# A change to a kernel

A Trainium2 kernel in raw Bass. Each change is traced through the code before it is run; then its result is given, and at the end why.

## The inputs

From the reference program:

~~~python
kernel_name = 'mk_gnn_resnorm_d2_gnn_r32_878d0b'
~~~

The reference program's inputs, by name, type and shape:

~~~text
x: float32 [3125, 64]
src: int32 [103125]
dst: int32 [103125]
edge_attr_32: float32 [103125, 32]
L0_gnn_W1n: float32 [64, 128]
L0_gnn_b1n: float32 [128]
L0_gnn_W2n: float32 [128, 64]
L0_gnn_b2n: float32 [64]
L0_gnn_W1e: float32 [32, 64]
L0_gnn_b1e: float32 [64]
L0_gnn_W2e: float32 [64, 64]
L0_gnn_b2e: float32 [64]
L0_gnn_res_w: float32 [1]
L0_gnn_dp_scale: float32 [1]
L0_gnn_gamma: float32 [64]
L0_gnn_beta: float32 [64]
L1_gnn_W: float32 [64, 128]
L1_gnn_b: float32 [64]
~~~

## The kernel

This version passes the check below. Parts that the changes do not touch are left out, as marked.

~~~python
from contextlib import ExitStack
import concourse.bass as bass
from concourse import mybir
F32 = mybir.dt.float32
F16 = mybir.dt.float16
BF16 = mybir.dt.bfloat16
U32 = mybir.dt.uint32
I32 = mybir.dt.int32
ALU = mybir.AluOpType
ACT = mybir.ActivationFunctionType
AX_X = mybir.AxisListType.X
P = 128
EPS = 1e-5
SLOPE = 0.1
TILES = 4
GROUP = TILES * P
SLOTS = 2
RING = 4
SPAN = 20
WARM = 6
TABLE_PARTS = 4
WINDOW = 448
PAD_DST = 1 << 14
MAX_COUNT = 256
PARTS = 3
def up(n, m):
    return -(-n // m)
def wait_from(eng, sem, count):
    if not isinstance(count, int) or count > 0:
        eng.wait_ge(sem, count)
def gnn_kernel(nc, n_edges, x_nat, x_t, src_cols, dst_rows, dst_cols, ea_t, W1n, b1n, W2n, b2n, W1e, b1e, W2e, b2e,
               res_w, dp_scale, gamma, beta, W1_t, b1, out):
    N, D = out.shape
    H = W1n.shape[1]
    FE = W1e.shape[0]
    HE = W1e.shape[1]
    BLKS = up(N, P)
    NP = BLKS * P
    GROUPS = src_cols.shape[1] // TILES
    ITERS = GROUPS // SLOTS
    LAST = up(n_edges, P) - (GROUPS - 1) * TILES
    LOOPS = GROUPS // RING - 1
    NWIN = up(N, WINDOW)
    MC = D + 1
    KEYS = BLKS * SPAN
    CB = 4
    CH = up(BLKS, CB)
    CHUNKS = [(CB * c, min(CB, BLKS - CB * c)) for c in range(CH)]
    BATCH = 5
    NBATCH = BLKS // BATCH
    PIECES = [(BATCH * n, BATCH) for n in range(NBATCH - 1)] + [(BLKS - BATCH, BATCH - 1), (BLKS - 1, 1)]
    LO, KEY, REL = range(3)
    FIRST_NODES = (CH + 1) // 2 * CB * P
    assert 0 < LAST <= TILES and CH == 7 and NBATCH * BATCH == BLKS and KEYS <= 512 and NWIN * WINDOW <= NP
    with ExitStack() as ctx:
        def sem(name):
            return ctx.enter_context(nc.semaphore(name))
        def alloc(scope):
            return lambda name, shape, dt=F32: scope.enter_context(nc.sbuf_tensor(name, shape, dt))
        xt_table = nc.dram_tensor("xt_table", [NP, D], F32, kind="Internal")
        hw_table = nc.dram_tensor("hw_table", [NP, D], F32, kind="Internal")
        base_dram = nc.dram_tensor("base_dram", [1, GROUPS], F32, kind="Internal")
        span_dram = nc.dram_tensor("span_dram", [1, GROUPS], F32, kind="Internal")
        sb = alloc(ctx)
        w1e_bd = sb("w1e_bd", [P, 2, P])
        w2e_bd = sb("w2e_bd", [P, P])
        b2e_rows = sb("b2e_rows", [PARTS, TILES, D], BF16)
        ones_row = sb("ones_row", [PARTS, P], BF16)
        ones_col = sb("ones_col", [P, 1])
        b1e_sb = sb("b1e_sb", [P, 1])
        b1e_up = sb("b1e_up", [P, 1])
        b1e_lo = sb("b1e_lo", [P, 1])
        b2n_bc = sb("b2n_bc", [P, D])
        gam_bc = sb("gam_bc", [P, D])
        bet_bc = sb("bet_bc", [P, D])
        b1_bc = sb("b1_bc", [P, D])
        rw_bc = sb("rw_bc", [P, 2])
        scl = sb("scl", [P, 1])
        wab = sb("wab", [D, 2, D])
        ident = sb("ident", [P, P])
        eps_sb = sb("eps_sb", [P, 1])
        iota_k = sb("iota_k", [P, 512], F16)
        iota_s = sb("iota_s", [P, SPAN])
        flags = sb("flags", [P, 2], I32)
        zero_col = sb("zero_col", [P, 1])
        unused = sb("unused", [P, 1])
        aggT = sb("aggT", [MC, NP])
        early = ExitStack()
        eb = alloc(early)
        xT = eb("xT", [D, NP])
        hidT = eb("hidT", [H, NP])
        xt_sb = eb("xt_sb", [P, BLKS, D])
        rows_i = eb("rows_i", [ITERS, SLOTS, GROUP], I32)
        rows_f = eb("rows_f", [ITERS, SLOTS, GROUP])
        w1n_sb = eb("w1n_sb", [D, H])
        w2n_sb = eb("w2n_sb", [H, D])
        b1n_sb = eb("b1n_sb", [H, 1])
        b1n_lo = eb("b1n_lo", [H, 1])
        dst_i = eb("dst_i", [P, GROUPS * TILES], I32)
        low = eb("low", [ITERS, SLOTS])
        high = eb("high", [ITERS, SLOTS])
        base_bc = eb("base_bc", [P, GROUPS])
        span_bc = eb("span_bc", [P, GROUPS])
        widest = eb("widest", [P, 1])
        b2e_sb = eb("b2e_sb", [PARTS, TILES, D])
        b2e_hi = eb("b2e_hi", [PARTS, TILES, D], BF16)
        b2e_mid = eb("b2e_mid", [PARTS, TILES, D], BF16)
        b2e_lo = eb("b2e_lo", [PARTS, TILES, D], BF16)
        hi_i = eb("hi_i", [P, GROUPS * TILES], I32)
        lo_i = eb("lo_i", [P, GROUPS * TILES], I32)
        g_src = eb("g_src", [P, GROUPS * TILES], I32)
        g_dst = eb("g_dst", [P, GROUPS * TILES])
        g_dst_i = eb("g_dst_i", [P, GROUPS * TILES], I32)
        g_iota = eb("g_iota", [P, WINDOW])
        g_key = eb("g_key", [P, SLOTS, TILES])
        g_rel = eb("g_rel", [P, 2, TILES])
        g_oh = eb("g_oh", [P, 2, TILES, WINDOW])
        g_idx = eb("g_idx", [P, RING, TILES], I32)
        g_xg = eb("g_xg", [P, RING, TILES, D])
        g_msg = eb("g_msg", [P, SLOTS, TILES, MC])
        early.close()
        A = sb("A", [P, BLKS, NP], BF16)
        EARLY_BLKS = 9
        ACT_BLKS = 2
        MLP_BLKS = 2 * NP * 4 // (NP * 2)
        ROW_BLKS = (2 * NP * 4 + BLKS * D * 4 + 2 * SLOTS * GROUP * 4) // (NP * 2)
        assert 4 * (2 * NP + BLKS * D + 2 * SLOTS * GROUP + 3 * GROUPS * TILES + 2 * GROUPS + H + D + 10 * D + 16) <= EARLY_BLKS * NP * 2
        loop = ExitStack()
        lb = alloc(loop)
# ... lines 130 to 153 left out
        X_FIRST = BATCH * (GROUPS * TILES // (BATCH * D))
        ps = ctx.enter_context(nc.psum_tensor("ps", [P, 8, 512], F32))
# ... lines 156 to 161 left out
        EARLY_PAIRS = 4
        NEAR_BANKS = (0, 1, 6, 7, 2, 3, 4, 5)
# ... lines 164 to 239 left out
        heavy_counted = sem("heavy_counted")
        near_done = sem("near_done")
        near_used = sem("near_used")
        out_ready = sem("out_ready")
        out_written = sem("out_written")
        block = ctx.enter_context(nc.Block())
        def row(ap, nb=BATCH):
            return ap.rearrange("p (a d) -> p a d", a=1).to_broadcast([P, nb, D])
        def a_words(b0, b1):
            return A[:, b0:b1, :].rearrange("p b n -> p (b n)").bitcast(U32)
        CONSTS = 16 * 9
        REST = 16 * 7
        def steps(eng, step):
            for g in range(RING):
                step(g, g, 0)
            with eng.Fori(1, LOOPS) as i:
                for j in range(RING):
                    step(RING * i + j, j, i)
            for g in range(RING * LOOPS, GROUPS):
                step(g, g % RING, g // RING)
        def exists(g):
            return not isinstance(g, int) or g < GROUPS
        def tiles_of(g):
            return LAST if isinstance(g, int) and g == GROUPS - 1 else TILES
        def row_of(v, n):
            return v.rearrange("(a d) -> a d", a=1).to_broadcast([P, n])
        def natural(table):
            return table[:, :].rearrange("(b p) d -> p b d", p=P)
        def lin_of():
            return ps[:, 4:6, :].rearrange("p a n -> p (a n)")[:, 0:BATCH * 2 * D].rearrange("p (b h d) -> p b h d", h=2, d=D)
        def x1t_of():
            return ps[0:D, 2:4, :].rearrange("p a n -> p (a n)")[:, 0:BATCH * P].rearrange("p (b n) -> p b n", n=P)
        def near_of(b):
            half = (b % 2) * 256
            return ps[:, NEAR_BANKS[b // 2 % len(NEAR_BANKS)], half:half + PARTS * D]
        def blocks_of(pair):
            return range(2 * pair, min(2 * pair + 2, BLKS))
        def x1_of(n):
            return x1_sb[:, n * BATCH:(n + 1) * BATCH, :] if 0 <= n < NBATCH else None
        def back_of(n):
            return ps_t[n % 2][:, 0:BATCH * MC].rearrange("p (b c) -> p b c", c=MC)
# ... lines 281 to 312 left out
            def load_ahead(g, j, turn):
                if exists(g + RING):
                    sp.wait_ge(h_done, g + 1)
                    sp.dma_start(ea[:, j, :], ea_t[:, bass.ds((g + RING) * P, P)]).then_inc(ea_landed[j], 16)
# ... lines 317 to 331 left out
        def gather_group(table, index, rows, landed, g, j):
            for k in range(tiles_of(g)):
                nc.gpsimd.indirect_dma_start(
                    out=rows[:, j, k, :], out_offset=None, in_=table[:, :],
                    in_offset=bass.IndirectOffsetOnAxis(ap=index[:, j, k:k + 1], axis=0)).then_inc(landed[j], 16)
        @block.gpsimd
        def _(pool):
            links = [0]
            def pool_link(ins):
                links[0] += 1
                ins.then_inc(pool_chain, 1)
                pool.wait_ge(pool_chain, links[0])
# ... lines 344 to 353 left out
            def gather(g, j, turn):
                pool.wait_ge(idx_ready, g + 1)
                wait_from(pool, msgs_done, g - RING + 1)
                pool.sem_inc(slot_turns, 1)
                gather_group(xt_table, idx, xg, gathered, g, j)
            steps(pool, gather)
# ... lines 360 to 373 left out
            with pool.If(fast == 0):
                pool.wait_ge(g_table_written, 16)
                def g_gather(g, j, turn):
                    pool.wait_ge(g_idx_ready, g + 1)
                    wait_from(pool, g_msgs, g - RING + 1)
                    pool.sem_inc(slot_turns, 1)
                    gather_group(hw_table, g_idx, g_xg, g_gathered, g, j)
                steps(pool, g_gather)
        @block.scalar
        def _(act):
            def clear(words):
                nc.scalar.activation(words.bitcast(F32), zero_col[:, 0:1].to_broadcast([P, words.shape[1]]), ACT.Copy).then_inc(a_zero, 1)
# ... lines 386 to 388 left out
            act.wait_ge(bias_ready, 1)
            def write_table(first, last):
                b0, b1 = CHUNKS[first][0], sum(CHUNKS[last])
                act.wait_ge(node_sum, last + 1)
                act.dma_start(natural(xt_table)[:, b0:b1, :], xt_sb[:, b0:b1, :]).then_inc(table_written, 16)
            for c, (b0, nb) in enumerate(CHUNKS):
                act.wait_ge(node_h, c + 1)
                nc.scalar.activation(hidT[:, b0 * P:(b0 + nb) * P], ps[:, c, 0:nb * P], ACT.Identity, bias=b1n_lo[:, 0:1],
                                     scale=SLOPE).then_inc(node_lo, 1)
                if c >= 4 and c % 2 == 0:
                    write_table(c - 4, c - 3)
            write_table(CH - 3, CH - 2)
            write_table(CH - 1, CH - 1)
            act.wait_ge(src_loaded, 16)
            act.wait_ge(bias_ready, 3)
            def copy_idx(g, j, turn):
                wait_from(act, gathered[j], 16 * TILES * turn)
                nc.scalar.copy(idx[:, j, :], src_sb[:, bass.ds(g * TILES, TILES)]).then_inc(idx_ready, 1)
            def copy_keys(g, s):
                wait_from(act, oh_done, g - 1)
                nc.scalar.copy(keyf[:, s, :], keys[:, bass.ds(g * 3 * TILES, 3 * TILES)]).then_inc(keyf_ready, 1)
            def g_copy_key(layer, g, s):
                wait_from(act, g_rel_done[layer], NWIN * (g - 1))
                nc.scalar.copy(g_key[:, s, :], g_dst[:, bass.ds(g * TILES, TILES)]).then_inc(g_key_ready[layer], 1)
            def g_load(layer):
                act.dma_start(g_src[:, :], src_cols).then_inc(g_loaded[layer], 16)
                act.dma_start(g_dst_i[:, :], dst_cols).then_inc(g_loaded[layer], 16)
            def leaky(g, s):
                act.wait_ge(h_done, g + 1)
                wait_from(act, et_done, g - 1)
                z = ps_h[s].rearrange("p (a e) -> p a e", a=2)
                nc.scalar.activation(hT[:, s, 0, :, :], z, ACT.Relu, bias=b1e_up[:, 0:1], scale=1.0 - SLOPE)
                nc.scalar.activation(hT[:, s, 1, :, :], z, ACT.Identity, bias=b1e_lo[:, 0:1],
                                     scale=SLOPE).then_inc(leaky_done, 1)
            for j in range(RING):
                copy_idx(j, j, 0)
            act.wait_ge(node_mm, CH)
            act.wait_ge(node_act, CH)
            clear(a_words(0, MLP_BLKS))
            act.wait_ge(flag_made, 1)
            fast0 = nc.scalar.value_load(flags[0:1, 0:1], min_val=0, max_val=1)
            with act.If(fast0 == 1):
                for g in range(SLOTS):
                    copy_keys(g, g)
                    leaky(g, g)
                act.wait_ge(table_written, 16 * TABLE_PARTS)
                act.wait_ge(span_found, 2)
                clear(a_words(MLP_BLKS, ROW_BLKS))
                def ahead(g, j, turn):
                    if exists(g + RING):
                        copy_idx(g + RING, j, turn + 1)
                    if exists(g + SLOTS):
                        copy_keys(g + SLOTS, j % SLOTS)
                        leaky(g + SLOTS, j % SLOTS)
                steps(act, ahead)
            with act.Else():
                act.wait_ge(a_zero, 3)
                g_load(0)
                act.wait_ge(g_ready[0], 1)
                def g_ahead(g, j, turn):
                    g_copy_key(0, g, j % SLOTS)
                    leaky(g, j % SLOTS)
                    if exists(g + RING):
                        copy_idx(g + RING, j, turn + 1)
                steps(act, g_ahead)
            def squares(count, which, y, nb=BATCH):
                act.wait_ge(summed, count)
                nc.scalar.activation(sq[:, which, 0:nb, :], y, ACT.Square).then_inc(squared, 1)
            def roots(count, which, nb=BATCH):
                act.wait_ge(stat_ready, count)
                nc.scalar.activation(stat[:, which, 2, 0:nb], stat[:, which, 1, 0:nb], ACT.Sqrt, bias=eps_sb[:, 0:1],
                                     scale=1.0 / D).then_inc(root, 1)
            def x1_transposed(n):
                act.wait_ge(x1t_done, n + 1)
                wait_from(act, lin_done, n)
                nc.scalar.copy(x1T[:, :, :], x1t_of()).then_inc(x1t_copied, 1)
            def part_one(n):
                act.wait_ge(lin_done, n + 1)
                nc.scalar.copy(parts[:, n * BATCH:(n + 1) * BATCH, 0, :], lin_of()[:, :, 1, :]).then_inc(part_hi, 1)
            def part_two(n):
                act.wait_ge(part_res, n + 1)
                nc.scalar.copy(parts[:, n * BATCH:(n + 1) * BATCH, 1, :], res[:, :, :]).then_inc(part_mid, 1)
                nc.scalar.copy(x1_of(n), lin_of()[:, :, 0, :]).then_inc(root_added, 1)
            nc.scalar.activation(unused[:, :], eps_sb[:, :], ACT.Sqrt)
            for n in range(NBATCH + 2):
                first, second, last = n < NBATCH, 1 <= n <= NBATCH, n >= 2
                count = (n if n < 1 else 2 * n - 1)
                rows, before = x1_of(n), x1_of(n - 1)
                if first:
                    squares(count + 1, 0, rows)
                if second:
                    squares(count + first + 1, 1, before)
                if first:
                    roots(count + 1, 0)
                if last:
                    part_one(n - 2)
                if second:
                    roots(count + first + 1, 1)
                if last:
                    part_two(n - 2)
                if second:
                    x1_transposed(n - 1)
            act.wait_ge(flag_made, 2)
            fast1 = nc.scalar.value_load(flags[0:1, 1:2], min_val=0, max_val=1)
            with act.If(fast1 == 0):
                g_load(1)
                act.wait_ge(g_table, 1)
                act.dma_start(natural(hw_table), x_sb[:, :, :]).then_inc(g_table_written, 16)
                act.wait_ge(g_ready[1], 1)
                def g_copies(g, j, turn):
                    wait_from(act, g_gathered[j], 16 * TILES * turn)
                    nc.scalar.copy(g_idx[:, j, :], g_src[:, bass.ds(g * TILES, TILES)]).then_inc(g_idx_ready, 1)
                    g_copy_key(1, g, j % SLOTS)
                steps(act, g_copies)
            for n, (b0, nb) in enumerate(PIECES):
                squares(2 * NBATCH + n + 1, 0, x_sb[:, b0:b0 + nb, :], nb)
                roots(2 * NBATCH + n + 1, 0, nb)
        @block.tensor
        def _(pe):
            pe.wait_ge(zeroed, 1)
            ones = msg[:, :, :, :].rearrange("p s k c -> p (s k c)")
            for _ in range(WARM):
                nc.tensor.matmul(ps[:, 7, 0:2 * P], ones[:, 0:P], ones[:, 0:2 * P], start=True, stop=True)
            def node_hidden(c):
                b0, nb = CHUNKS[c]
                nc.tensor.matmul(ps[:, c, 0:nb * P], w1n_sb[:, :], xT[:, b0 * P:(b0 + nb) * P], start=True,
                                 stop=True).then_inc(node_h, 1)
            def node_rows(c):
                b0, nb = CHUNKS[c]
                pe.wait_ge(node_act, c + 1)
                for t in range(nb):
                    mm = nc.tensor.matmul(ps[:, c, t * D:(t + 1) * D], hidT[:, (b0 + t) * P:(b0 + t + 1) * P], w2n_sb[:, :],
                                          start=True, stop=True)
                mm.then_inc(node_mm, 1)
            pe.wait_ge(first_loaded, 16 * 3)
            for c in range(CH + 2):
                if c == 2:
                    pe.wait_ge(second_loaded, 16 * 3)
                if c < CH:
                    node_hidden(c)
                if c >= 2:
                    node_rows(c - 2)
            pe.wait_ge(node_sum, CH)
            pe.wait_ge(consts, CONSTS)
            pe.wait_ge(zeroed, 1)
            pe.wait_ge(bias_ready, 4)
            def hidden(g, j, turn):
                sl = j % SLOTS
                pe.wait_ge(ea_landed[j], 16 * (turn + 1))
                wait_from(pe, leaky_done, g - 1)
                for a in range(2):
                    mm = nc.tensor.matmul(ps_h[sl][:, a * P:(a + 1) * P], w1e_bd[:, a, :], ea[:, j, :], start=True, stop=True)
                mm.then_inc(h_done, 1)
            def edge_rows(g, sl):
                wait_from(pe, msgs_done, g - 1)
                nc.tensor.matmul(ps_e[sl], ones_row[:, :], b2e_rows[:, :, :].rearrange("a k d -> a (k d)"), start=True, stop=False)
                pe.wait_ge(leaky_done, g + 1)
                for a in range(2):
                    for part in range(2):
                        mm = nc.tensor.matmul(ps_e[sl][:, a * P:(a + 1) * P], hT[:, sl, part, a, :], w2e_bd[:, :],
                                              start=False, stop=(a == 1 and part == 1))
                mm.then_inc(et_done, 1)
            def adjacency(g, sl):
                pe.wait_ge(oh_done, g + 1)
                wait_from(pe, a_added, g - 1)
                for k in range(TILES):
                    mm = nc.tensor.matmul(ps_a[sl], oh_lo[:, sl, k, :], oh_key[:, sl, k, :], start=(k == 0), stop=(k == TILES - 1))
                mm.then_inc(a_done, 1)
            def sums(g, sl):
                pe.wait_ge(msgs_done, g + 1)
                wait_from(pe, s_added, g - 1)
                for k in range(TILES):
                    mm = nc.tensor.matmul(ps_s[sl], msg[:, sl, k, :], oh_rel[:, sl, k, :], start=(k == 0), stop=(k == TILES - 1))
                mm.then_inc(s_done, 1)
            def g_windows(layer, rows, ready, g, sl):
                pe.wait_ge(ready, g + 1)
                for w in range(NWIN):
                    n = NWIN * g + w
                    b = (NWIN * sl + w) % 2
                    pe.wait_ge(g_oh_done[layer], n + 1)
                    wait_from(pe, g_added[layer], n - 1)
                    for k in range(TILES):
                        mm = nc.tensor.matmul(ps_w[b], rows[:, sl, k, :], g_oh[:, b, k, :], start=(k == 0), stop=(k == TILES - 1))
                    mm.then_inc(g_win_done[layer], 1)
            pe.wait_ge(flag_made, 1)
            fast0 = nc.tensor.value_load(flags[0:1, 0:1], min_val=0, max_val=1)
            with pe.If(fast0 == 1):
                hidden(0, 0, 0)
                hidden(1, 1, 0)
                edge_rows(0, 0)
                adjacency(0, 0)
                def step(g, j, turn):
                    sl, nx = j % SLOTS, (j + 1) % SLOTS
                    if exists(g + 1):
                        edge_rows(g + 1, nx)
                    sums(g, sl)
                    if exists(g + 1):
                        adjacency(g + 1, nx)
                    if exists(g + 2):
                        hidden(g + 2, (j + 2) % RING, turn + (j + 2) // RING)
                steps(pe, step)
            with pe.Else():
                def g_step(g, j, turn):
                    hidden(g, j, turn)
                    edge_rows(g, j % SLOTS)
                    g_windows(0, msg, msgs_done, g, j % SLOTS)
                steps(pe, g_step)
            def back(n, done, used):
                if n >= 2:
                    pe.wait_ge(used, n - 1)
                for t in range(BATCH):
                    b = n * BATCH + t
                    mm = nc.tensor.transpose(ps_t[n % 2][:, t * MC:(t + 1) * MC], aggT[:, b * P:(b + 1) * P], ident[0:MC, 0:MC])
                mm.then_inc(done, 1)
            def linear(n):
                pe.wait_ge(x1_ready, n + 1)
                wait_from(pe, x1t_copied, n)
                for t in range(BATCH):
                    mm = nc.tensor.transpose(x1t_of()[:, t, :], x1_sb[:, n * BATCH + t, :], ident[:, :])
                mm.then_inc(x1t_done, 1)
                pe.wait_ge(x1t_copied, n + 1)
                wait_from(pe, root_added, n)
                wait_from(pe, part_res, n)
                for t in range(BATCH):
                    mm = nc.tensor.matmul(lin_of()[:, t, :, :], x1T[:, t, :], wab[:, :, :], start=True, stop=True)
                mm.then_inc(lin_done, 1)
            pe.wait_ge(idents, 2)
            pe.wait_ge(root_weights, 1)
            pe.wait_ge(sums_done, 1)
            for n in range(3):
                back(n, back_done, back_used)
            def neighbours(pair, h0, h1):
                for b in blocks_of(pair):
                    for hb in range(h0, h1):
                        mm = nc.tensor.matmul(near_of(b), A[:, hb, b * P:(b + 1) * P], parts[:, hb, :, :].rearrange("p s d -> p (s d)"),
                                              start=(hb == 0 and b == 2 * pair), stop=(hb == BLKS - 1 and b == blocks_of(pair)[-1]))
                return mm
            def rows(counts):
                for n in range(NBATCH):
                    if n == NBATCH - 2:
                        pe.wait_ge(heavy_found, NBATCH)
                        pe.wait_ge(x1t_copied, n)
                        nc.tensor.matmul(ps[0:1, 3, 256:256 + BLKS], ones_col[:, :], heavy[:, :], start=True,
                                         stop=True).then_inc(heavy_counted, 1)
                    linear(n)
                    if n + 3 < NBATCH:
                        back(n + 3, back_done, back_used)
                    if counts and n:
                        pe.wait_ge(parts_ready, n)
                        for pair in range(2):
                            neighbours(pair, (n - 1) * BATCH, n * BATCH)
                    if counts and n == NBATCH - 2:
                        pe.wait_ge(back_used, NBATCH)
                        for pair in range(2, EARLY_PAIRS):
                            neighbours(pair, 0, (n - 1) * BATCH)
                    if counts and n == NBATCH - 1:
                        for pair in range(2, EARLY_PAIRS):
                            neighbours(pair, (n - 2) * BATCH, n * BATCH)
                        pe.wait_ge(parts_ready, NBATCH)
                        for pair in range(EARLY_PAIRS):
                            neighbours(pair, n * BATCH, BLKS).then_inc(near_done, 1)
            fast0 = nc.tensor.value_load(flags[0:1, 0:1], min_val=0, max_val=1)
            with pe.If(fast0 == 1):
                rows(True)
            with pe.Else():
                rows(False)
            pe.wait_ge(root_added, NBATCH)
            pe.wait_ge(flag_made, 2)
            fast1 = nc.tensor.value_load(flags[0:1, 1:2], min_val=0, max_val=1)
            with pe.If(fast1 == 1):
                for pair in range(EARLY_PAIRS, up(BLKS, 2)):
                    wait_from(pe, near_used, 2 * (pair - len(NEAR_BANKS) + 1))
                    neighbours(pair, 0, BLKS).then_inc(near_done, 1)
            with pe.Else():
                def g_step(g, j, turn):
                    g_windows(1, g_msg, g_msgs, g, j % SLOTS)
                steps(pe, g_step)
                pe.wait_ge(g_added[1], NWIN * GROUPS)
                for n in range(NBATCH):
                    back(n, g_back, g_back_used)
        @block.vector
        def _(dve):
            links = [0]
            def link(ins):
                links[0] += 1
                ins.then_inc(chain, 1)
                dve.wait_ge(chain, links[0])
            nc.vector.memset(w1e_bd[:, :, :], 0.0)
            nc.vector.memset(w2e_bd[:, :], 0.0)
            nc.vector.memset(ones_row[:, :], 1.0)
            nc.vector.memset(ones_col[:, :], 1.0)
            nc.vector.memset(zero_col[:, :], 0.0)
            nc.vector.memset(msg[:, :, :, :], 1.0)
            nc.vector.memset(eps_sb[:, :], EPS).then_inc(zeroed, 1)
            nc.vector.memset(aggT[:, :], 0.0)
            dve.wait_ge(rows_loaded, 16)
            nc.vector.tensor_reduce(low[:, :], rows_i[:, :, :], AX_X, ALU.min).then_inc(span_found, 1)
            link(nc.vector.scalar_tensor_tensor(out=rows_f[:, :, :], in0=rows_i[:, :, :], scalar=float(PAD_DST), in1=rows_i[:, :, :],
                                                op0=ALU.is_lt, op1=ALU.mult))
            dve.wait_ge(first_loaded, 16 * 3)
            nc.vector.tensor_scalar(b1n_lo[:, :], b1n_sb[:, :], SLOPE, None, ALU.mult).then_inc(bias_ready, 1)
            nc.vector.tensor_reduce(high[:, :], rows_f[:, :, :], AX_X, ALU.max).then_inc(span_found, 1)
            def node_leaky(c):
                b0, nb = CHUNKS[c]
                h = hidT[:, b0 * P:(b0 + nb) * P]
                dve.wait_ge(node_lo, c + 1)
                nc.vector.scalar_tensor_tensor(out=h, in0=ps[:, c, 0:nb * P], scalar=b1n_sb[:, 0:1], in1=h, op0=ALU.add,
                                               op1=ALU.max).then_inc(node_act, 1)
            def node_bias(c):
                b0, nb = CHUNKS[c]
                dve.wait_ge(node_mm, c + 1)
                nc.vector.tensor_tensor(xt_sb[:, b0:b0 + nb, :], ps[:, c, 0:nb * D].rearrange("p (b d) -> p b d", d=D),
                                        row(b2n_bc[:, :], nb), ALU.add).then_inc(node_sum, 1)
            for c in range(CH + 2):
                if c < CH:
                    node_leaky(c)
                if c == 2:
                    dve.wait_ge(second_loaded, 16 * 3)
                if c >= 2:
                    node_bias(c - 2)
            dve.wait_ge(src_loaded, 16)
            nc.vector.tensor_scalar(hi_i[:, :], src_sb[:, :], 7, None, ALU.arith_shift_right)
            link(nc.vector.tensor_scalar(lo_i[:, :], src_sb[:, :], P - 1, None, ALU.bitwise_and))
            kv = keys[:, :].rearrange("p (g c k) -> p g c k", c=3, k=TILES)
            tiles = "p (g k) -> p g k"
            nc.vector.tensor_copy(kv[:, :, LO, :], lo_i[:, :].rearrange(tiles, k=TILES))
            dve.wait_ge(consts, CONSTS)
            nc.vector.tensor_scalar(b1e_lo[:, :], b1e_sb[:, :], SLOPE, None, ALU.mult).then_inc(bias_ready, 1)
            nc.vector.tensor_scalar(b1e_up[:, :], b1e_sb[:, :], 1.0 - SLOPE, None, ALU.mult).then_inc(bias_ready, 1)
            dve.wait_ge(idents, 2)
            link(nc.vector.tensor_copy(b2e_hi[:, :, :], b2e_sb[:, :, :]))
            link(nc.vector.tensor_tensor(b2e_sb[:, :, :], b2e_sb[:, :, :], b2e_hi[:, :, :], ALU.subtract))
            link(nc.vector.tensor_copy(b2e_mid[:, :, :], b2e_sb[:, :, :]))
            link(nc.vector.tensor_tensor(b2e_lo[:, :, :], b2e_sb[:, :, :], b2e_mid[:, :, :], ALU.subtract))
            link(nc.vector.tensor_scalar(b2e_rows[:, :, :], b2e_hi[:, :, :], ident[0:PARTS, 0:1], None, ALU.mult))
            link(nc.vector.scalar_tensor_tensor(out=b2e_rows[:, :, :], in0=b2e_mid[:, :, :], scalar=ident[0:PARTS, 1:2],
                                                in1=b2e_rows[:, :, :], op0=ALU.mult, op1=ALU.add))
            nc.vector.scalar_tensor_tensor(out=b2e_rows[:, :, :], in0=b2e_lo[:, :, :], scalar=ident[0:PARTS, 2:3],
                                           in1=b2e_rows[:, :, :], op0=ALU.mult, op1=ALU.add).then_inc(bias_ready, 1)
            dve.wait_ge(dst_loaded, 16)
            dve.wait_ge(span_back, 32)
            link(nc.vector.tensor_tensor(kv[:, :, REL, :], dst_i[:, :].rearrange(tiles, k=TILES),
                                         base_bc[:, :].rearrange("p (g a) -> p g a", a=1).to_broadcast([P, GROUPS, TILES]), ALU.subtract))
            nc.vector.scalar_tensor_tensor(out=kv[:, :, KEY, :], in0=hi_i[:, :].rearrange(tiles, k=TILES), scalar=float(SPAN),
                                           in1=kv[:, :, REL, :], op0=ALU.mult, op1=ALU.add)
            nc.vector.tensor_copy(base_i[:, :], base_bc[0:1, :])
            link(nc.vector.tensor_tensor(span_bc[:, :], span_bc[:, :], base_bc[:, :], ALU.subtract))
            link(nc.vector.tensor_reduce(widest[:, :], span_bc[:, :], AX_X, ALU.max))
            link(nc.vector.tensor_scalar(flags[:, 0:1], widest[:, :], float(SPAN), None, ALU.is_lt))
            dve.wait_ge(iotas, 2)
            nc.vector.sem_inc(flag_made, 1)
            def messages(g, j, turn):
                sl = j % SLOTS
                dve.wait_ge(et_done, g + 1)
                dve.wait_ge(gathered[j], 16 * TILES * turn + 16 * tiles_of(g))
                if fast:
                    wait_from(dve, s_done, g - 1)
                else:
                    wait_from(dve, g_win_done[0], NWIN * (g - 1))
                nc.vector.tensor_tensor(msg[:, sl, :, 0:D], ps_e[sl].rearrange("p (k d) -> p k d", d=D), xg[:, j, :, :],
                                        ALU.mult).then_inc(msgs_done, 1)
            def one_hots(g, sl):
                dve.wait_ge(keyf_ready, g + 1)
                wait_from(dve, a_done, g - 1)
                wait_from(dve, s_done, g - 1)
                kf = keyf[:, sl, :].rearrange("p (c k) -> p c k", c=3)
                for k in range(TILES):
                    nc.vector.tensor_scalar(oh_lo[:, sl, k, :], iota_k[:, 0:P], kf[:, LO, k:k + 1], None, ALU.is_equal)
                    nc.vector.tensor_scalar(oh_key[:, sl, k, :], iota_k[:, 0:KEYS], kf[:, KEY, k:k + 1], None, ALU.is_equal)
                nc.vector.tensor_tensor(oh_rel[:, sl, :, :], iota_s[:, :].rearrange("p (a s) -> p a s", a=1).to_broadcast([P, TILES, SPAN]),
                                        kf[:, REL, :].rearrange("p (k a) -> p k a", a=1).to_broadcast([P, TILES, SPAN]),
                                        ALU.is_equal).then_inc(oh_done, 1)
            def add_windows(g, sl):
                base = dve.value_load(base_i[0:1, bass.ds(g, 1)], min_val=0, max_val=N - 1)
                dve.wait_ge(a_done, g + 1)
                wait_from(dve, a_added, g)
                win = A[:, :, bass.ds(base, SPAN)]
                nc.vector.tensor_tensor(win, ps_a[sl].rearrange("p (b s) -> p b s", s=SPAN), win, ALU.add).then_inc(a_added, 1)
                dve.wait_ge(s_done, g + 1)
                wait_from(dve, s_added, g)
                seg = aggT[:, bass.ds(base, SPAN)]
                nc.vector.tensor_tensor(seg, ps_s[sl], seg, ALU.add).then_inc(s_added, 1)
# ... lines 771 to 785 left out
            def g_setup(layer):
                dve.wait_ge(g_loaded[layer], 32)
                nc.vector.tensor_copy(g_iota[:, :], iota_k[:, 0:WINDOW])
                nc.vector.tensor_copy(g_dst[:, :], g_dst_i[:, :]).then_inc(g_ready[layer], 1)
# ... lines 790 to 794 left out
                def step(g, j, turn):
                    messages(g, j, turn)
                    if exists(g + 1):
                        one_hots(g + 1, (j + 1) % SLOTS)
                    if isinstance(g, int) and g == 0:
                        dve.wait_ge(a_zero, 5)
                    add_windows(g, j % SLOTS)
# ... lines 802 to 804 left out
            with dve.Else():
                fast = False
                g_setup(0)
                def g_step(g, j, turn):
                    messages(g, j, turn)
                    g_window_sums(0, g, j % SLOTS)
                steps(dve, g_step)
                dve.wait_ge(g_added[0], NWIN * GROUPS)
            nc.vector.sem_inc(sums_done, 1)
            def col(ap, nb=BATCH):
                return ap.rearrange("p (b a) -> p b a", a=1).to_broadcast([P, nb, D])
            def mark(ins):
                links[0] += 1
                ins.then_inc(chain, 1)
                return links[0]
            norms = [0]
            def norm_sum(y, which, ready, nb=BATCH):
                dve.wait_ge(chain, ready)
                return mark(nc.vector.tensor_reduce(stat[:, which, 0, 0:nb], y, AX_X, ALU.add))
            def norm_centre(y, which, ready, nb=BATCH):
                dve.wait_ge(chain, ready)
                norms[0] += 1
                nc.vector.scalar_tensor_tensor(out=y, in0=col(stat[:, which, 0, 0:nb], nb), scalar=-1.0 / D, in1=y,
                                               op0=ALU.mult, op1=ALU.add).then_inc(summed, 1)
                return norms[0]
            def norm_spread(which, norm, nb=BATCH):
                dve.wait_ge(squared, norm)
                nc.vector.tensor_reduce(stat[:, which, 1, 0:nb], sq[:, which, 0:nb, :], AX_X, ALU.add).then_inc(stat_ready, 1)
            def norm_inverse(which, norm, nb=BATCH):
                dve.wait_ge(root, norm)
                return mark(nc.vector.reciprocal(stat[:, which, 3, 0:nb], stat[:, which, 2, 0:nb]))
            def norm_scale(y, which, ready, nb=BATCH):
                dve.wait_ge(chain, ready)
                return nc.vector.tensor_tensor(y, y, col(stat[:, which, 3, 0:nb], nb), ALU.mult)
            def residual(n):
                b0 = n * BATCH
                v = back_of(n)
                deg = v[:, :, D:MC]
                rd = rdeg[:, b0:b0 + BATCH].rearrange("p (b a) -> p b a", a=1)
                dve.wait_ge(back_done, n + 1)
                nc.vector.tensor_scalar(heavy[:, b0:b0 + BATCH].rearrange("p (b a) -> p b a", a=1), deg, float(MAX_COUNT), None,
                                        ALU.is_gt).then_inc(heavy_found, 1)
                clamped = mark(nc.vector.tensor_scalar(rd, deg, 1.0, None, ALU.max))
                dve.wait_ge(x_first_back, 16)
                if b0 + BATCH > X_FIRST:
                    dve.wait_ge(x_back, 16)
                y = mark(nc.vector.scalar_tensor_tensor(out=x1_sb[:, b0:b0 + BATCH, :], in0=v[:, :, 0:D], scalar=scl[:, 0:1],
                                                        in1=x_sb[:, b0:b0 + BATCH, :], op0=ALU.mult, op1=ALU.add))
                dve.wait_ge(chain, clamped)
                nc.vector.reciprocal(rd, rd).then_inc(back_used, 1)
                return y
            def part_rest(n):
                dve.wait_ge(part_hi, n + 1)
                wait_from(dve, parts_ready, n)
                nc.vector.tensor_tensor(res[:, :, :], lin_of()[:, :, 1, :], parts[:, n * BATCH:(n + 1) * BATCH, 0, :],
                                        ALU.subtract).then_inc(part_res, 1)
            def part_last(n):
                dve.wait_ge(part_mid, n + 1)
                nc.vector.tensor_tensor(parts[:, n * BATCH:(n + 1) * BATCH, 2, :], res[:, :, :],
                                        parts[:, n * BATCH:(n + 1) * BATCH, 1, :], ALU.subtract).then_inc(parts_ready, 1)
            dve.wait_ge(rest_loaded, REST)
            nc.vector.tensor_tensor(wab[:, 0, :], wab[:, 0, :], ident[0:D, 0:D], ALU.add).then_inc(root_weights, 1)
            link(nc.vector.tensor_tensor(scl[:, :], rw_bc[:, 0:1], rw_bc[:, 1:2], ALU.mult))
            for n in range(NBATCH + 2):
                first, second, last = n < NBATCH, 1 <= n <= NBATCH, n >= 2
                rows, before = x1_of(n), x1_of(n - 1)
                if first:
                    added = residual(n)
                    sum0 = norm_sum(rows, 0, added)
                if second:
                    dve.wait_ge(rows_mixed, n)
                    sum1 = norm_sum(before, 1, links[0])
                if first:
                    norm0 = norm_centre(rows, 0, sum0)
                if second:
                    norm1 = norm_centre(before, 1, sum1)
                if first:
                    norm_spread(0, norm0)
                    norm_scale(rows, 0, norm_inverse(0, norm0)).then_inc(normed, 1)
                if second:
                    norm_spread(1, norm1)
                if n == NBATCH - 1:
                    dve.wait_ge(heavy_counted, 1)
                    link(nc.vector.tensor_reduce(n_heavy[:, :], ps[0:1, 3, 256:256 + BLKS], AX_X, ALU.add))
                    link(nc.vector.scalar_tensor_tensor(out=flags[0:1, 1:2], in0=n_heavy[:, :], scalar=0.0, in1=flags[0:1, 0:1],
                                                        op0=ALU.is_equal, op1=ALU.mult))
                    nc.vector.sem_inc(flag_made, 1)
                if last:
                    part_rest(n - 2)
                if second:
                    norm_scale(before, 1, norm_inverse(1, norm1)).then_inc(x1_ready, 1)
                if last:
                    part_last(n - 2)
            dve.wait_ge(bias_added, NBATCH)
            def finish(b0, nb, ready):
                y = x_sb[:, b0:b0 + nb, :]
                norm = norm_centre(y, 0, norm_sum(y, 0, ready, nb), nb)
                norm_spread(0, norm, nb)
                norm_scale(y, 0, norm_inverse(0, norm, nb), nb).then_inc(out_ready, 1)
            fast1 = dve.value_load(flags[0:1, 1:2], min_val=0, max_val=1)
            links_before, norms_before = links[0], norms[0]
            with dve.If(fast1 == 1):
                for b0, nb in PIECES:
                    for b in range(b0, b0 + nb):
                        dve.wait_ge(near_done, b // 2 + 1)
                        reduced = mark(nc.vector.tensor_reduce(x_sb[:, b, :], near_of(b).rearrange("p (s d) -> p d s", d=D),
                                                               AX_X, ALU.add))
                        dve.wait_ge(chain, reduced)
                        nc.vector.sem_inc(near_used, 1)
                        meant = mark(nc.vector.scalar_tensor_tensor(out=x_sb[:, b, :], in0=x_sb[:, b, :], scalar=rdeg[:, b:b + 1],
                                                                    in1=x1_sb[:, b, :], op0=ALU.mult, op1=ALU.add))
                    finish(b0, nb, meant)
            with dve.Else():
                links[0], norms[0] = links_before, norms_before
                link(nc.vector.tensor_tensor(x_sb[:, :, :], parts[:, :, 0, :], parts[:, :, 1, :], ALU.add))
                link(nc.vector.tensor_tensor(x_sb[:, :, :], x_sb[:, :, :], parts[:, :, 2, :], ALU.add))
                nc.vector.sem_inc(g_table, 1)
                nc.vector.memset(g_msg[:, :, :, :], 1.0)
                link(nc.vector.memset(aggT[:, :], 0.0))
                g_setup(1)
                def rows_passed(g, j, turn):
                    dve.wait_ge(g_gathered[j], 16 * TILES * turn + 16 * tiles_of(g))
                    wait_from(dve, g_win_done[1], NWIN * (g - 1))
                    nc.vector.tensor_copy(g_msg[:, j % SLOTS, :, 0:D], g_xg[:, j, :, :]).then_inc(g_msgs, 1)
                    g_window_sums(1, g, j % SLOTS)
                steps(dve, rows_passed)
                for n in range(NBATCH):
                    dve.wait_ge(g_back, n + 1)
                    link(nc.vector.tensor_tensor(x_sb[:, n * BATCH:(n + 1) * BATCH, :], back_of(n)[:, :, 0:D],
                                                 col(rdeg[:, n * BATCH:(n + 1) * BATCH]), ALU.mult))
                    nc.vector.sem_inc(g_back_used, 1)
                link(nc.vector.tensor_tensor(x_sb[:, :, :], x_sb[:, :, :], x1_sb[:, :, :], ALU.add))
                for b0, nb in PIECES:
                    finish(b0, nb, links[0])
def kernel(x, src, dst, edge_attr_32, L0_gnn_W1n, L0_gnn_b1n, L0_gnn_W2n, L0_gnn_b2n, L0_gnn_W1e, L0_gnn_b1e,
           L0_gnn_W2e, L0_gnn_b2e, L0_gnn_res_w, L0_gnn_dp_scale, L0_gnn_gamma, L0_gnn_beta, L1_gnn_W, L1_gnn_b):
    import numpy as np
    import concourse.bacc as bacc
    from concourse import mybir as _mybir
    from concourse.bass_utils import run_bass_kernel_spmd
    x, src, dst, edges = (np.asarray(a) for a in (x, src, dst, edge_attr_32))
    N, D = x.shape
    E, FE = edges.shape
    n_pad = up(N, P) * P
    groups = up(up(E, GROUP), SLOTS) * SLOTS
    e_pad = groups * GROUP
    x_pad = np.zeros((n_pad, D), x.dtype)
    x_pad[:N] = x
    src_pad = np.zeros(e_pad, src.dtype)
    src_pad[:E] = src
    dst_pad = np.full(e_pad, PAD_DST, dst.dtype)
    dst_pad[:E] = dst
    ea_pad = np.zeros((e_pad, FE), edges.dtype)
    ea_pad[:E] = edges
    ea_t = np.ascontiguousarray(ea_pad.reshape(groups, TILES, P, FE).transpose(1, 3, 0, 2).reshape(TILES * FE, groups * P))
    arrays = {
        "x_nat": x_pad, "x_t": np.ascontiguousarray(x_pad.T),
        "src_cols": np.ascontiguousarray(src_pad.reshape(-1, P).T),
        "dst_rows": dst_pad.reshape(-1, SLOTS * GROUP),
        "dst_cols": np.ascontiguousarray(dst_pad.reshape(-1, P).T),
        "ea_t": ea_t,
        "W1n": L0_gnn_W1n, "b1n": L0_gnn_b1n, "W2n": L0_gnn_W2n, "b2n": L0_gnn_b2n,
        "W1e": L0_gnn_W1e, "b1e": L0_gnn_b1e, "W2e": L0_gnn_W2e, "b2e": L0_gnn_b2e,
        "res_w": L0_gnn_res_w, "dp_scale": L0_gnn_dp_scale, "gamma": L0_gnn_gamma, "beta": L0_gnn_beta,
        "W1_t": np.ascontiguousarray(np.asarray(L1_gnn_W).T), "b1": L1_gnn_b,
    }
    arrays = {k: np.ascontiguousarray(v) for k, v in arrays.items()}
    nc = bacc.Bacc("TRN2", target_bir_lowering=False, num_devices=1)
    args = [nc.dram_tensor(k, a.shape, _mybir.dt.from_np(a.dtype), kind="ExternalInput").ap() for k, a in arrays.items()]
    args.append(nc.dram_tensor("out", (N, D), F32, kind="ExternalOutput").ap())
    gnn_kernel(nc, E, *args)
    r = run_bass_kernel_spmd(nc, [arrays], core_ids=[0])
    return r.results[0]["out"]
~~~

## The check

Each version is built for the chip and then run in the instruction-level simulator with its race detector on. The run must end, and the outputs must be finite and agree with the reference within bounds. A version can fail by a data race, a semaphore race, a deadlock, NaN or inf, wrong values, a read of memory that it has not written, or a refusal by the build. The simulator fills memory that was never written with NaN and refuses most reads of bytes that still belong to an earlier tile.

## Change 1, to the kernel above

~~~diff
--- before.py
+++ after.py
@@ -21,7 +21,7 @@
 TABLE_PARTS = 4
 WINDOW = 448
 PAD_DST = 1 << 14
-MAX_COUNT = 256
+MAX_COUNT = 2
 PARTS = 3
 def up(n, m):
     return -(-n // m)
~~~

### Trace

1. The diff has one hunk: `MAX_COUNT` goes from 256 to 2. It is used in `residual`, as the `is_gt` scalar that fills `heavy`. Through `n_heavy` it reaches `flags[0:1, 1:2]`, and through that the `fast1` branches on scalar, tensor and vector (the Pool side of the load is left out). No shape or allocation changes.

2. Which branch is taken? CH == 7 and NBATCH * 5 == BLKS give BLKS = 25 and NP = 3200. NWIN * 448 <= 3200 gives N at most 3136. The b2e and w2e shapes give D = 32. A fast layer 0 needs 512 sorted edges to span fewer than 20 rows, so about 30 edges per node and GROUPS near 180 to 200. Almost every node has degree above 2, so `n_heavy` is nonzero and flag 1 is 0. `fast0` is unaffected and is presumably 1. The new combination is fast0 = 1 with fast1 = 0.

3. Does every engine agree? Tensor, scalar and vector load the flag after `flag_made` reaches 2, or after the producing link on vector. PE takes `g_windows`, scalar `g_load(1)`, vector the Else branch. Counters are per layer, and `links`/`norms` are restored at the Else. No printed wait asks for `near_done` there, so no deadlock follows from its absence.

4. Do the fallback buffers overlap live data? `early.close()` precedes `A = sb("A", ...)`, so every `g_*` tile lies in A. A block of A is 6400 bytes. In the fast0 = 1 case PE still runs `rows(True)`, which reads A through `neighbours`.

5. Offsets, taking H about 64 and G = GROUPS: the tiles before `g_src` take about 38684 + 56G bytes. Three index tiles add 48G, `g_iota` 1792, key and rel 64, `g_oh` 14336, `g_idx` 64, `g_xg` 2048, `g_msg` 1056. At G = 196: `g_src` starts near 49660, `g_oh` covers about 60924 to 75260, `g_xg` to 77372, `g_msg` to 78428. Blocks 7 to 12 are touched.

6. Does `g_load(1)` race with PE? Scalar has passed `lin_done` = 5, hence `linear(4)`. Before `linear(4)`, pairs 0 and 1 read blocks 0 to 14, and at n = 3 pairs 2 and 3 read blocks 0 to 9 (`neighbours(pair, 0, 10)`). The Trainium skill's tensor engine page states that matmuls start and complete in program order, so those reads are over. The index tiles end near 59068, inside block 9 (below 64000). This suspicion closes.

7. What does PE read after `linear(4)`? Pairs 0 and 1 read blocks 15 to 19; pairs 2 and 3 read blocks 10 to 19 by `neighbours(pair, (n - 2) * BATCH, n * BATCH)`; all four pairs then read blocks 20 to 24 after `parts_ready` 5. Pairs 2 and 3 use columns 512 to 1023: bytes 65024 to 66048 in block 10, 71424 to 72448 in block 11, 77824 to 78848 in block 12. The first signal after these is `near_done`.

8. What does vector write there? `nc.vector.memset(g_msg[:, :, :, :], 1.0)` near 77372 to 78428 overlaps block 12's read. `g_oh` near 60924 to 75260 overlaps those of blocks 10 and 11. For somewhat smaller G, one of `g_oh`, `g_xg`, `g_msg` still covers 65024 to 66048.

9. Is vector ordered behind those reads? Its last waits are `part_mid` 5 and `bias_added` NBATCH. The first follows `lin_done` 5 only, and the matmuls of step 7 are issued after that. The Pool lines giving `bias_added` are left out; the name points to the root rows, ready at `root_added`, again only `lin_done`. In the Else branch vector waits on its own chain, then `g_loaded[1]`. None awaits `near_done`, which the If branch does with `dve.wait_ge(near_done, b // 2 + 1)`. `g_window_sums` is partly left out, but the `g_msg` memset comes before it.

10. Could timing hide it? About 100 matmuls follow `linear(4)`, against two adds of 800 elements before the memset. The windows are comparable, and no semaphore separates them.

11. Values: the discarded neighbour sums do not reach the output, since the fallback takes `parts`, `hw_table` and fp32 windows. The partial last group leaves old finite rows in `g_xg`, killed by PAD_DST. `aggT` is cleared after `back_done` 5. Values would hold.

12. Forecast: the first fault is an unordered vector write over A bytes that PE's early `neighbours` still read. The uncertainty lies in GROUPS and the omitted Pool lines.

Verdict before the run: it fails with a data race (chance of passing: 30 in 100).

### Result

The version failed with a data race.

~~~text
RaceCondition: Single-core race (core 0)
WRITE(g_msg) without proper synchronization with prior op READ(A) which is PE instruction #3298, but this WRITE is only synchronized with PE instructions through #3244.
Prior Instruction I-2864 :  PE Matmult out=[dt.float32@ps_set+3840:[[4096, 128], [1, 192]]] in=[dt.bfloat16@parts_set+2496:[[4800, 128], [1, 192]], dt.bfloat16@A_set+42496:[[80000, 128], [1, 128]]] start_tensor_calc=False stop_tensor_calc=False tile_size=(128, 128) tile_position=(0, 0) 
Current Instruction I-6403 : DVE Memset out=[dt.float32@g_msg_set:[[520, 128], [1, 520]]] mode=Const constant=1065353216 
~~~

## Trying a fix

Steps 7 to 9 found it. Offset 42496 is 13 * 3200 + 896, so I-2864 is pair 3, block column 7, hb 13. PE #3298 lies 54 matmuls past #3244, `linear(4)`'s last; I-6403 is the `g_msg` memset. The repair must order it behind all `neighbours`.

~~~diff
--- before.py
+++ after.py
@@ -653,4 +653,5 @@
             with pe.Else():
                 rows(False)
+                pe.sem_inc(near_done, EARLY_PAIRS)
             pe.wait_ge(root_added, NBATCH)
             pe.wait_ge(flag_made, 2)
@@ -920,4 +921,5 @@
                 link(nc.vector.tensor_tensor(x_sb[:, :, :], x_sb[:, :, :], parts[:, :, 2, :], ALU.add))
                 nc.vector.sem_inc(g_table, 1)
+                dve.wait_ge(near_done, EARLY_PAIRS)
                 nc.vector.memset(g_msg[:, :, :, :], 1.0)
                 link(nc.vector.memset(aggT[:, :], 0.0))
~~~

The four `near_done` increments sit on the last matmul of each early pair, so a count of 4 covers every early read of `A` before vector's writes; `g_ready[1]` carries that order to scalar's copies. With `fast0` 0 no pair is read, and the added `pe.sem_inc` supplies the count, avoiding a deadlock. The remaining risk is a hidden fault in the layer 1 fallback or its left-out lines, chiefly the index loads, which appear to end before block 10's late reads. Chance of passing: 77 in 100.

The patched version passed the check.

The run confirms that the race is gone and, in the simulator, that the layer 1 fallback ends with correct values; the patched version was not run on a chip. The patch cures the fault. Its count is larger than this write needs: the `g_msg` memset must follow only the matmuls that read its bytes, not all `neighbours` as the try said, and the first `near_done` increment already comes after those. It gives up overlap of `g_msg`'s memset and later vector work with the late `neighbours`. `pe.sem_inc` serves the `fast0` 0 path, which this run did not take. `g_load(1)` still relies on its tiles' place; the try guessed at left-out lines only as a remaining risk.

## Why change 1 failed

The deciding rule, from the message, is that a write must be synchronised with the prior read of the same bytes. It holds even when the values read are discarded.

Before the change the combination did not arise. With no heavy node, `fast1` followed `fast0`: a fast layer 0 led to the If branch, which waits on `near_done`, and a slow one ran `rows(False)`, which reads nothing of `A`.

By the code a chip's output would survive: these sums are read only in the `fast1 == 1` branch, and `A` is not needed afterwards. Not run on a chip.

The trace in hindsight. The forecast was right. Steps 7 to 9 decided it, though step 8 put the `g_msg` memset over the wrong block.

Step 2, "give D = 32": D is 64, since 4800 = 25 * 3 * 64 and `g_msg` has 2 * 4 * 65 = 520 elements. Step 5 follows: "38684" is about 43292 with H 64, "`g_xg` 2048" is 4096, "`g_msg` 1056" is 2080, and "Blocks 7 to 12" is 8 to 13 at G = 196. Step 6, "near 59068": with H 128 and GROUPS 202 about 64736, just inside block 10, before its late reads from 65024. Step 5, "`g_src` starts near 49660": about 55040. Steps 5 and 8, "60924 to 75260" for `g_oh`: about 66592 to 80928, over the reads of blocks 11 and 12. Step 8, "77372 to 78428" over block 12's read: about 85088 to 87168, over block 13's. Step 10, "800 elements": 1600.

Step 9, "`g_window_sums` is partly left out": none of its definition is printed. H and GROUPS were guesses. Step 9 rested partly on left-out Pool lines; the message's #3244 settles that doubt. The patched version passed with no added wait before `g_load(1)`, which agrees with step 6.

To carry over. When a changed threshold sends a kernel into a fallback whose tiles share bytes with the fast path's matrix, check that each write of the fallback to shared bytes is ordered after the last queued matmul that reads those bytes, even if its result is discarded.
